# A change to a kernel

A Trainium2 kernel in raw Bass for eight cores. Each change is traced through the code before it is run; then its result is given, and at the end why.

## The inputs

From the reference program:

~~~python
kernel_name = 'mk_sandwich_d2_jaxref_1024_e2c6a9'
~~~

The reference program's inputs, by name, type and shape, before any split over the cores:

~~~text
L0_attn_x: float32 [8, 4096, 1024]
L0_attn_W: float32 [1024, 3072]
L0_ffn_w1: float32 [4096, 1024]
L0_ffn_b1: float32 [4096]
L0_ffn_w2: float32 [1024, 4096]
L0_ffn_b2: float32 [1024]
L0_ffn_gamma: float32 [1024]
L0_ffn_beta: float32 [1024]
L1_attn_wq: float32 [1024, 1024]
L1_attn_wk_down: float32 [1024, 64]
L1_attn_wv_down: float32 [1024, 64]
L1_attn_wk_up: float32 [32, 128]
L1_attn_wv_up: float32 [32, 128]
L1_attn_wo: float32 [1024, 1024]
L1_ffn_w1: float32 [4096, 1024]
L1_ffn_w2: float32 [1024, 4096]
~~~

## The kernel

This version passes the check below. Parts that the changes do not touch are left out, as marked.

~~~python
import contextlib
import numpy as np
import concourse.bass as bass
import concourse.mybir as mybir
from concourse.bass_utils import run_bass_kernel_spmd
F32 = mybir.dt.float32
BF16 = mybir.dt.bfloat16
F8 = mybir.dt.float8e4
U8 = mybir.dt.uint8
AF = mybir.ActivationFunctionType
ALU = mybir.AluOpType
AX = mybir.AxisListType
T = 4096
D = 1024
HID = 4096
NT = T // 128
NB = T // 512
EPS = 1e-5
NEG = -1.0e30
def set_dims(t):
    global T, NT, NB
    T, NT, NB = t, t // 128, t // 512
class MK:
    def __init__(self, phases=("l0a", "l0f", "l1"), debug=False):
        self.phases = phases
# ... lines 26 to 32 left out
        d["x"] = nc.dram_tensor("x", [T, D], F32, kind=ei).ap()
        d["wqkT0"] = nc.dram_tensor("wqkT0", [2 * D, D], F32, kind=ei).ap()
        d["wv0"] = nc.dram_tensor("wv0", [D, D], F32, kind=ei).ap()
        d["w1T_0"] = nc.dram_tensor("w1T_0", [D, HID], F32, kind=ei).ap()
        d["b1_0"] = nc.dram_tensor("b1_0", [HID], F32, kind=ei).ap()
        d["w2T_0"] = nc.dram_tensor("w2T_0", [HID, D], F32, kind=ei).ap()
        d["b2_0"] = nc.dram_tensor("b2_0", [D], F32, kind=ei).ap()
        d["gam0"] = nc.dram_tensor("gam0", [D], F32, kind=ei).ap()
        d["bet0"] = nc.dram_tensor("bet0", [D], F32, kind=ei).ap()
        d["wqT1"] = nc.dram_tensor("wqT1", [D, D], F32, kind=ei).ap()
        d["wkd1"] = nc.dram_tensor("wkd1", [D, 64], F32, kind=ei).ap()
        d["wvd1"] = nc.dram_tensor("wvd1", [D, 64], F32, kind=ei).ap()
        d["wkuT"] = nc.dram_tensor("wkuT", [128, 32], F32, kind=ei).ap()
        d["wvuT"] = nc.dram_tensor("wvuT", [128, 32], F32, kind=ei).ap()
        d["wo1"] = nc.dram_tensor("wo1", [D, D], F32, kind=ei).ap()
        d["w1T_1"] = nc.dram_tensor("w1T_1", [D, HID], F32, kind=ei).ap()
        d["w2T_1"] = nc.dram_tensor("w2T_1", [HID, D], F32, kind=ei).ap()
        for L in range(2):
            for k in (1, 2):
                d["wq%d_%d" % (k, L)] = nc.dram_tensor(
                    "wq%d_%d" % (k, L), [128, 8 * HID], U8).ap()
        d["out"] = nc.dram_tensor("out", [T, D], F32, kind=eo).ap()
        d["xres"] = nc.dram_tensor("xres", [T, D], F32,
                                   kind=eo if debug else "Internal").ap()
        self.d = d
        def sb(name, shape, dt, stack=None):
            return (stack or self._stack).enter_context(nc.sbuf_tensor(name, shape, dt))
        self.sb = sb
        def ps(name, shape, dt):
            return self._stack.enter_context(nc.psum_tensor(name, shape, dt))
# ... lines 63 to 65 left out
        self.magic = sb("magic", [128, 1], F32)
        self.nmagic = sb("nmagic", [128, 1], F32)
        self.onesq = sb("onesq", [128, 128], F32)
        self.neghalf = sb("neghalf", [128, 1], F32)
        self.wpart = [sb("wpart%d" % k, [128, 33], F32) for k in range(2)]
        self.sw = [sb("sw%d" % k, [128, 4], F32) for k in range(2)]
        self.q = {k: [] for k in ("sy", "v", "s", "t", "g")}
        self.psS = ps("psS", [128, 2048], F32)
        self.psO = ps("psO", [128, 1024], F32)
        self.psP = ps("psP", [128, 1024], F32)
        self.semh = {}
        for s in ("ld", "v", "s", "t", "g", "b", "xa0", "xa1", "pt0", "pt1",
                  "pt2", "pt3", "lb", "wr0", "wr1", "wr2", "xT0", "xT1", "hT0", "hT1", "fx0", "fx1",
                  "fx2", "fx3", "fx4", "fo0", "fo1", "ws0", "ws1", "ws2", "ws3",
                  "ax0", "ax1", "ax2", "ax3", "aT0", "aT1", "am0", "am1", "ao0", "ao1",
                  "az0", "az1", "bl0", "bl1", "bs0", "bs1", "w1c0", "w1c1", "w1c2", "w1c3",
                  "w2c"):
            self.semh[s] = self._stack.enter_context(nc.semaphore(s))
            self.cnt[s] = 0
        self.block = self._stack.enter_context(nc.Block())
    def mark(self, instr, s, n=None):
        if n is None:
            n = 1 if s in ("v", "s", "t", "g", "b") else 16
        self.cnt[s] += n
        instr.then_inc(self.semh[s], n)
        return self.cnt[s]
    def w(self, eng, s, v=None):
        eng.wait_ge(self.semh[s], self.cnt[s] if v is None else v)
    def barrier(self):
        blk, me = self.block, self
        @blk.sync
        def _(e):
            me.mark(e.nop(), "b")
        snap = dict(me.cnt)
        for sec in (blk.sync, blk.vector, blk.scalar, blk.tensor, blk.gpsimd):
            @sec
            def _(e):
                for s in me.semh:
                    e.wait_ge(me.semh[s], snap[s])
    def trans(self, te, out_ap, in_ap, start, stop):
        return te.matmul(out_ap, in_ap, self.identb[:], is_transpose=True,
                         start=start, stop=stop, skip_group_check=True)
    def build(self):
        self.setup_consts()
        if "l0a" in self.phases:
            self.l0_attn()
        if "l0f" in self.phases:
            self.ffn(0)
        if "l1" in self.phases:
            self.layer1()
        self.finish()
        self._stack.close()
        return self.nc
    def setup_consts(self):
        me, blk = self, self.block
# ... lines 121 to 148 left out
                            scalar2=1.5 * 2.0**23,
                            op0=ALU.mult, op1=ALU.add)
            v.drain()
            me.mark(v.tensor_scalar(out=me.nmagic[:], in0=me.magic[:],
                                    scalar1=-1.0, scalar2=None, op0=ALU.mult), "v")
        self.barrier()
    def l0_attn(self):
        me, d, put = self, self.d, self.put
        CW = min(1024, T)
        with contextlib.ExitStack() as outer:
            def sb(name, shape, dt, stack=outer):
                return self.sb("b_" + name, shape, dt, stack)
            xnT = sb("xnT", [128, NB, 8, 512], BF16)
            vres = sb("vres", [128, NT, D], BF16)
            mw = sb("mw", [128, 8, D], BF16)
            bn = [sb("bn%d" % k, [128, 12], F32) for k in range(2)]
            st = [sb("st%d" % k, [128, 8], F32) for k in range(4)]
            half = self.neghalf
            psA = [self.psS[:, 0:1024], self.psS[:, 1024:2048]]
# ... lines 168 to 170 left out
            def slot():
                k = a_n[0] % 2
                a_n[0] += 1
                return k, psA[k], psA_free[k]
            def pow_half(s, src, dst, tok):
                return put("g", lambda e: e.tensor_tensor(
                    out=s[:, dst:dst + 1], in0=s[:, src:src + 1], in1=half[:],
                    op=ALU.pow), [tok], "g")
            with contextlib.ExitStack() as ph:
# ... lines 180 to 200 left out
                def load_x(t):
                    x_ld[t] = put("sy", lambda e: e.dma_start(
                        out=xt[t % 4][:], in_=d["x"][t * 128:t * 128 + 128, :]),
                        [x_free.get(t - 4)], "ax%d" % (t % 4), 16)
# ... lines 205 to 265 left out
                AT = min(12, NT)
                mrdy = None
                for t in range(NT + 2):
# ... lines 269 to 272 left out
                    for _ in range(2 if t + 1 < AT else 16):
                        if wleft:
                            it = wleft.pop(0)
                            wqk_rdy = load_w(d["wqkT0"], it, wqk[:, it, :])
                    if t >= 2:
                        if t - 2 == AT - 2:
                            mrdy = fold()
                        v_rdy = values(t - 2)
                self.barrier_q()
            with contextlib.ExitStack() as ph:
                pp = [sb("pp%d" % k, [128, T], BF16, ph) for k in range(2)]
                pT = [sb("pT%d" % k, [128, CW // 128, 128], BF16, ph) for k in range(4)]
                zb = [sb("zb%d" % k, [128, D], BF16, ph) for k in range(2)]
                zT = [sb("zT%d" % k, [128, 8, 128], BF16, ph) for k in range(2)]
                xr = [sb("xr%d" % k, [128, D], F32, ph) for k in range(2)]
                yz = [sb("yz%d" % k, [128, D], F32, ph) for k in range(2)]
                ngm = [sb("ngm%d" % k, [128, 4], F32, ph) for k in range(2)]
                sm = [sb("sm%d" % k, [128, 4], F32, ph) for k in range(2)]
                fa = [sb("fa%d" % k, [128, 4], F32, ph) for k in range(2)]
                dn = [sb("dn%d" % k, [128, 8], F32, ph) for k in range(2)]
                NC = T // CW
                stg = [sb("stg%d" % k, [128, 1024], F32, ph) for k in range(2)]
                oq = [sb("oq%d" % k, [128, 1024], F8, ph) for k in range(2)]
                def one(mm, read, dep):
                    k, ps, fr = slot()
                    tok = put("t", lambda e: mm(e, ps), [fr, dep], "t")
                    psA_free[k] = read(ps, tok)
                bg = self.ternary(0, stg, oq, one)
                paid = [0.0]
                def background(cols):
                    paid[0] += 132.0 * cols / (T * (T + 128) // 256)
                    while paid[0] >= 1.0:
                        paid[0] -= 1.0
                        next(bg, None)
                z_rdy, zb_free, zT_free = {}, {}, {}
                pp_free, pT_free, pT_rdy = {}, [None] * 4, {}
                den_rdy, dn_free, fa_free = {}, {}, {}
                x_free, yz_free = {}, {}
                sv_free = {}
                pT_n = [0]
                def first(i):
                    return (128 * i) // CW
                def form_z(i):
                    k, ps, fr = slot()
                    B, c0 = i // 4, (i % 4) * 128
                    mm = None
                    for e2 in range(2):
                        for a in range(8):
                            mm = put("t", lambda e, e2=e2, a=a: e.matmul(
                                ps[:, e2 * 512:e2 * 512 + 512], xnT[:, B, a, c0:c0 + 128],
                                mw[:, a, e2 * 512:e2 * 512 + 512], start=(a == 0),
                                stop=(a == 7)), [fr], "t" if e2 == 1 and a == 7 else None)
                    p = i % 2
                    psA_free[k] = put("s", lambda e: e.activation(
                        out=zb[p][:], in_=ps, func=AF.Copy, bias=0.0, scale=1.0),
                        [mm, zb_free.get(i - 2)], "s")
                    z_rdy[i] = zb_free[i] = put("sy", lambda e: e.dma_start_transpose(
                        out=zT[p][:], in_=zb[p][:]), [psA_free[k], zT_free.get(i - 2)],
                        "hT%d" % p, 16)
                def scores(i, c):
                    k, ps, fr = slot()
                    p = i % 2
                    lo = max(128 * i, CW * c)
                    o0 = lo - CW * c
                    mm = None
                    for b in range(o0 // 512, CW // 512):
                        a = max(o0 - b * 512, 0)
                        B = (CW * c) // 512 + b
                        for dc in range(8):
                            last = dc == 7 and b == CW // 512 - 1
                            mm = put("t", lambda e, a=a, b=b, B=B, dc=dc: e.matmul(
                                ps[:, b * 512 + a:b * 512 + 512], zT[p][:, dc, :],
                                xnT[:, B, dc, a:512], start=(dc == 0), stop=(dc == 7)),
                                [fr, z_rdy[i]], "t" if last else None)
                    sc = ps[:, o0:CW]
                    tok = mm
                    if c == first(i):
                        tok = put("v", lambda e: e.tensor_tensor(
                            out=ps[:, o0:o0 + 128], in0=ps[:, o0:o0 + 128],
                            in1=me.amask[:], op=ALU.add), [mm], "v")
                        me.vdrain()
                    mx = put("v", lambda e: e.tensor_reduce(
                        out=ngm[p][:, c:c + 1], in_=sc, axis=AX.X, op=ALU.max,
                        negate=True), [tok, fa_free.get(i - 2)], "v")
                    row = pp[p][:, lo:CW * c + CW]
                    ex = put("s", lambda e: e.activation(
                        out=row, in_=sc, func=AF.Exp, bias=ngm[p][:, c:c + 1],
                        scale=1.0), [mx, pp_free.get(i - 2)], "s")
                    psA_free[k] = put("v", lambda e: e.scalar_tensor_tensor(
                        out=row, in0=sc, scalar=0.0, in1=row, op0=ALU.not_equal,
                        op1=ALU.mult, accum_out=sm[p][:, c:c + 1]),
                        [ex, sv_free.get(i - 2)], "v")
                    if c == NC - 1:
                        zT_free[i] = mm
                    background(CW * c + CW - lo)
                def weigh(i):
                    p, c0 = i % 2, first(i)
                    me.vdrain()
                    nm = put("v", lambda e: e.tensor_reduce(
                        out=dn[p][:, 0:1], in_=ngm[p][:, c0:NC], axis=AX.X, op=ALU.min),
                        [dn_free.get(i - 2)], "v")
                    fx = put("s", lambda e: e.activation(
                        out=fa[p][:, c0:NC], in_=ngm[p][:, c0:NC], func=AF.Exp,
                        bias=dn[p][:, 0:1], scale=-1.0), [nm], "s")
                    fa_free[i] = None
                    last = None
                    for c in range(c0, NC):
                        lo = max(128 * i, CW * c)
                        row = pp[p][:, lo:CW * c + CW]
                        n = pT_n[0] % 4
                        pT_n[0] += 1
                        rd = put("v", lambda e, row=row, c=c: e.tensor_scalar(
                            out=row, in0=row, scalar1=fa[p][:, c:c + 1], scalar2=None,
                            op0=ALU.mult), [fx], "v")
                        nk = (CW * c + CW - lo) // 128
                        last = put("sy", lambda e, row=row, n=n, nk=nk:
                                   e.dma_start_transpose(out=pT[n][:, 0:nk, :], in_=row),
                                   [rd, pT_free[n]], "pt%d" % n, 16)
                        pT_rdy[i, c] = (n, nk, last)
                    pp_free[i] = last
                    put("v", lambda e: e.tensor_tensor(
                        out=dn[p][:, 1:1 + NC - c0], in0=sm[p][:, c0:NC],
                        in1=fa[p][:, c0:NC], op=ALU.mult))
                    me.vdrain()
                    den_rdy[i] = put("v", lambda e: e.tensor_reduce(
                        out=dn[p][:, 5:6], in_=dn[p][:, 1:1 + NC - c0], axis=AX.X,
                        op=ALU.add), (), "v")
                    fa_free[i] = sv_free[i] = den_rdy[i]
                def product(i, c):
                    n, nk, tok = pT_rdy[i, c]
                    y = psB[i % 2]
                    j0 = (CW * c + CW) // 128 - nk
                    mm = None
                    for j in range(nk):
                        for e2 in range(2):
                            last = j == nk - 1 and e2 == 1
                            mm = put("t", lambda e, j=j, e2=e2: e.matmul(
                                y[:, e2 * 512:e2 * 512 + 512], pT[n][:, j, :],
                                vres[:, j0 + j, e2 * 512:e2 * 512 + 512],
                                start=(c == first(i) and j == 0),
                                stop=(c == NC - 1 and j == nk - 1)),
                                [tok, psB_free[i % 2]], "t" if last else None)
                    pT_free[n] = mm
                    return mm
                def finish_tile(i, mm):
                    k = i % 2
                    s, b, y, zz, dd = st[i % 4], bn[k], psB[k], yz[k], dn[k]
                    ldx = put("sy", lambda e: e.dma_start(
                        out=xr[k][:], in_=d["x"][i * 128:i * 128 + 128, :]),
                        [x_free.get(i - 2)], "xa%d" % k, 16)
                    for e2 in range(2):
                        put("v", lambda e, e2=e2: e.bn_stats(
                            out=b[:, e2 * 6:e2 * 6 + 6],
                            in_=y[:, e2 * 512:e2 * 512 + 512]),
                            [mm, psB_free[k]])
                    me.vdrain()
                    ag = put("v", lambda e: e.bn_aggr(out=s[:, 0:2], in_=b[:]), (), "v")
                    t1 = put("g", lambda e: e.tensor_tensor(
                        out=dd[:, 6:7], in0=dd[:, 5:6], in1=dd[:, 5:6], op=ALU.mult),
                        [den_rdy[i]], "g")
                    t1 = put("g", lambda e: e.tensor_scalar(
                        out=dd[:, 7:8], in0=dd[:, 6:7], scalar1=EPS, scalar2=None,
                        op0=ALU.mult), [t1], "g")
                    dn_free[i] = t1 = put("g", lambda e: e.tensor_tensor(
                        out=s[:, 2:3], in0=s[:, 1:2], in1=dd[:, 7:8], op=ALU.add),
                        [t1, ag], "g")
                    rs = pow_half(s, 2, 3, t1)
                    nb = put("g", lambda e: e.tensor_tensor(
                        out=s[:, 4:5], in0=s[:, 0:1], in1=s[:, 3:4], op=ALU.mult),
                        [rs], "g")
                    nb = put("g", lambda e: e.tensor_scalar(
                        out=s[:, 5:6], in0=s[:, 4:5], scalar1=-1.0, scalar2=None,
                        op0=ALU.mult), [nb], "g")
                    nz = put("s", lambda e: e.activation(
                        out=zz[:], in_=y, func=AF.Identity, bias=s[:, 5:6],
                        scale=s[:, 3:4]), [nb, yz_free.get(i - 2)], "s")
                    psB_free[k] = nz
                    ad = put("g", lambda e: e.tensor_tensor(
                        out=zz[:], in0=zz[:], in1=xr[k][:], op=ALU.add), [nz, ldx], "g")
                    x_free[i] = ad
                    yz_free[i] = put("sy", lambda e: e.dma_start(
                        out=d["xres"][i * 128:i * 128 + 128, :], in_=zz[:]), [ad],
                        "az%d" % k, 16)
                form_z(0)
                for c in range(NC):
                    scores(0, c)
                weigh(0)
                if NT > 1:
                    form_z(1)
                for i in range(NT):
                    if i + 2 < NT:
                        form_z(i + 2)
                    mm = None
                    for c in range(first(i), NC):
                        if i + 1 < NT and c >= first(i + 1):
                            scores(i + 1, c)
                        mm = product(i, c)
                    if i + 1 < NT:
                        weigh(i + 1)
                    finish_tile(i, mm)
                for _ in bg:
                    pass
                self.barrier_q()
    def layer1(self):
        me, d, put = self, self.d, self.put
        with contextlib.ExitStack() as ph:
            def sb(name, shape, dt, stack=ph):
                return self.sb("a_" + name, shape, dt, stack)
            w1q = sb("w1q", [128, 8, HID], F8)
            w2q = sb("w2q", [128, 32, D], F8)
            ph_inner = contextlib.ExitStack()
            def sbi(name, shape, dt):
                return sb(name, shape, dt, ph_inner)
            qz = [[sbi("qz%d_%d" % (k, g), [128, 4, 512], BF16) for g in range(2)]
                  for k in range(3)]
# ... lines 488 to 641 left out
            def ln_load(t):
                l_ld[t] = put("sy", lambda e: e.dma_start(
                    out=xl[t % 2][:], in_=d["xres"][t * 128:t * 128 + 128, :]),
                    [xl_free.get(t - 2)], "ax%d" % (t % 2), 16)
# ... lines 646 to 833 left out
            def av_step(i, j, p, ex):
                mm = None
                for g in range(2):
                    mm = put("t", lambda e, g=g: e.matmul(
                        acc, vz[:, j, g, :], pT[p][:, g * 512:g * 512 + 512],
                        start=(j == 0 and g == 0), stop=(j == i and g == 1)),
                        [ex[g], acc_free[0]], "t" if g == 1 else None)
                pT_free[p] = mm
                return mm
# ... lines 843 to 910 left out
            def drain_side():
                while side:
                    advance()
# ... lines 914 to 927 left out
            AHEAD = 6
# ... lines 929 to 944 left out
            for i, j in flat:
# ... lines 946 to 953 left out
                while done < want:
                    units[done]()
                    done += 1
                if prev is not None:
                    pi, pj, tok = prev
                    mm = av_step(pi, pj, *tok)
                    if pi == pj:
                        side.append(finish_tile(pi, mm))
                advance()
                prev = (i, j, cur)
                if j == i:
                    if i + 2 < NT:
                        side.append(finish_max(i + 2, nc_))
                    if (i + AHEAD) % 4 == 3 and i + AHEAD < NT:
                        project((i + AHEAD) // 4)
            pi, pj, tok = prev
            side.append(finish_tile(pi, av_step(pi, pj, *tok)))
            drain_side()
            self.ffn(1, (w1q, w2q, w1_rdy, w2_rdy), ph_inner)
    def put(self, eng, fn, waits=(), sem=None, n=1):
        tok = None
        if sem is not None:
            self.cnt[sem] += n
            tok = (sem, self.cnt[sem])
        self.q[eng].append((tuple(w for w in waits if w is not None), fn, sem, n))
        return tok
    def flush(self):
        blk = self.block
        for name, sec in (("sy", blk.sync), ("v", blk.vector), ("s", blk.scalar),
# ... lines 983 to 986 left out
            def _(e):
                for waits, fn, sem, n in todo:
# ... lines 989 to 993 left out
                    if sem is not None:
                        ins.then_inc(self.semh[sem], n)
    def vdrain(self):
        self.put("v", lambda e: e.drain())
    def ternary(self, L, stg, oq, one):
        d, put = self.d, self.put
        sw = self.sw[L]
        items = [(wi, ps, n) for wi in range(2) for ps in range(2) for n in range(32)]
        lds, sfree, stored, rdy = {}, {}, {}, {}
        def piece(wi, n):
            if wi == 0:
                return d["w1T_%d" % L][n // 4 * 128:n // 4 * 128 + 128,
                                       n % 4 * 1024:n % 4 * 1024 + 1024]
            return d["w2T_%d" % L][n * 128:n * 128 + 128, :]
        def load(m):
            wi, ps, n = items[m]
            lds[m] = put("s", lambda e: e.dma_start(out=stg[m % 2][:], in_=piece(wi, n)),
                         [sfree.get(m - 2)], "bl%d" % (m % 2), 16)
        load(0)
        load(1)
        for m, (wi, ps, n) in enumerate(items):
            k = m % 2
            part = self.wpart[wi]
            if ps == 0:
                sfree[m] = put("s", lambda e, k=k, n=n, part=part: e.activation(
                    out=stg[k][:], in_=stg[k][:], func=AF.Abs, bias=0.0, scale=1.0,
                    accum_out=part[:, n:n + 1]), [lds[m]], "s")
            else:
                rd = put("s", lambda e, k=k, wi=wi: e.activation(
                    out=stg[k][:], in_=stg[k][:], func=AF.Identity, bias=self.magic[:],
                    scale=sw[:, 2 * wi:2 * wi + 1]), [lds[m], rdy[wi]], "s")
                sfree[m] = put("s", lambda e, k=k: e.activation(
                    out=oq[k][:], in_=stg[k][:], func=AF.Sign, bias=self.nmagic[:],
                    scale=1.0, saturate=False), [rd, stored.get(m - 2)], "s")
                stored[m] = put("s", lambda e, k=k, wi=wi, n=n: e.dma_start(
                    out=d["wq%d_%d" % (wi + 1, L)][:, n * 1024:n * 1024 + 1024],
                    in_=oq[k][:].bitcast(U8)), [sfree[m]], "bs%d" % k, 16)
            if m + 2 < len(items):
                load(m + 2)
            if ps == 0 and n == 31:
                tot = put("v", lambda e, part=part: e.tensor_reduce(
                    out=part[:, 32:33], in_=part[:, 0:32], axis=AX.X, op=ALU.add),
                    [sfree[m]], "v")
                def mm(e, ps_, part=part):
                    return e.matmul(ps_[:, 0:1], self.onesq[:], part[:, 32:33],
                                    start=True, stop=True)
                def read(ps_, tok, wi=wi):
                    t = put("v", lambda e: e.tensor_scalar(
                        out=sw[:, 2 * wi + 1:2 * wi + 2], in0=ps_[:, 0:1],
                        scalar1=1.0 / (HID * D), scalar2=EPS, op0=ALU.mult, op1=ALU.max),
                        [tok], "v")
                    self.vdrain()
                    rdy[wi] = put("v", lambda e: e.reciprocal(
                        out=sw[:, 2 * wi:2 * wi + 1], in_=sw[:, 2 * wi + 1:2 * wi + 2]),
                        (), "v")
                    return t
                one(mm, read, tot)
            yield
    def ffn(self, L, held=None, before=None):
        me, d, put = self, self.d, self.put
        dst = d["xres"] if L == 0 else d["out"]
        NX = 5
        with contextlib.ExitStack() as ph:
            def sb(name, shape, dt):
                return self.sb("%s_%d" % (name, L), shape, dt, ph)
            sw = self.sw[L]
            if held is not None:
                self.barrier_q()
                before.close()
                w1q, w2q, w1_rdy, w2_rdy = held
            else:
                w1q = sb("w1q", [128, 8, HID], F8)
                w2q = sb("w2q", [128, 32, D], F8)
                w1_rdy = [put("sy", lambda e, c=c: e.dma_start(
                    out=w1q[:, :, c * 1024:c * 1024 + 1024].bitcast(U8),
                    in_=d["wq1_%d" % L].rearrange("p (c h) -> p c h", c=8)
                    [:, :, c * 1024:c * 1024 + 1024]), (), "w1c%d" % c, 16)
                    for c in range(4)]
            if L == 0:
                b1r = sb("b1r", [128, HID], F32)
                gar = sb("gar", [128, D], F32)
                ber = sb("ber", [128, D], F32)
                b2r = sb("b2r", [128, D], F32)
                brd = None
                for dest, name in ((b1r, "b1_0"), (gar, "gam0"), (ber, "bet0"),
                                   (b2r, "b2_0")):
                    brd = put("sy", lambda e, dest=dest, name=name: e.dma_start(
                        out=dest[:], in_=d[name].partition_broadcast(128)), (), "lb", 16)
            h = sb("h", [128, HID], F32)
            hq = [sb("hq%d" % k, [128, HID], BF16) for k in range(2)]
            hqT = [sb("hqT%d" % k, [128, 32, 128], BF16) for k in range(2)]
            xt = [sb("xt%d" % k, [128, D], F32) for k in range(NX)]
            y = sb("y", [128, D], F32)
            xq = [sb("xq%d" % k, [128, D], BF16) for k in range(2)]
            xqT = [sb("xqT%d" % k, [128, 8, 128], BF16) for k in range(2)]
            z = [sb("z%d" % k, [128, D], F32) for k in range(2)]
            bnx = [sb("bnx%d" % k, [128, 12], F32) for k in range(2)]
            bnz = [sb("bnz%d" % k, [128, 12], F32) for k in range(2)]
            st = [sb("st%d" % k, [128, 16], F32) for k in range(4)]
            zst = [sb("zst%d" % k, [128, 8], F32) for k in range(2)]
            ps1 = [self.psS[:, 0:1024], self.psS[:, 1024:2048]]
            ps2 = [self.psO[:, 0:1024], self.psP[:, 0:1024]]
            x_ld, x_free = {}, {}
            xqT_rdy, xq_free, xqT_free, rs1 = {}, {}, {}, {}
            hqT_rdy, hq_free, hqT_free = {}, {}, {}
            ps1_free, ps2_free = [None, None], [None, None]
            bg = None
            if L == 0:
                stg = [sb("stg%d" % k, [128, 1024], F32) for k in range(2)]
                oq = [sb("oq%d" % k, [128, 1024], F8) for k in range(2)]
                def one(mm, read, dep):
                    tok = put("t", lambda e: mm(e, ps1[0]), [ps1_free[0], dep], "t")
                    ps1_free[0] = read(ps1[0], tok)
                bg = self.ternary(1, stg, oq, one)
            h_free = [None]
            f2_done, z_free = {}, {}
            half = self.neghalf
            def load_x(t):
                x_ld[t] = put("sy", lambda e: e.dma_start(
                    out=xt[t % NX][:], in_=d["xres"][t * 128:t * 128 + 128, :]),
                    [x_free[t - NX]] if t >= NX else (), "fx%d" % (t % NX), 16)
            def front(t):
                x, s, bn = xt[t % NX], st[t % 4], bnx[t % 2]
                put("v", lambda e: e.bn_stats(out=bn[:, 0:6], in_=x[:, 0:512]), [x_ld[t]])
                put("v", lambda e: e.bn_stats(out=bn[:, 6:12], in_=x[:, 512:1024]))
                me.vdrain()
                agg = put("v", lambda e: e.bn_aggr(out=s[:, 0:2], in_=bn[:]), (), "v")
                t1 = put("g", lambda e: e.tensor_scalar(
                    out=s[:, 2:3], in0=s[:, 1:2], scalar1=EPS, scalar2=None, op0=ALU.add),
                    [agg], "g")
                t1 = put("g", lambda e: e.tensor_tensor(
                    out=s[:, 3:4], in0=s[:, 2:3], in1=half[:], op=ALU.pow), [t1], "g")
                if L == 0:
                    t1 = put("g", lambda e: e.tensor_tensor(
                        out=s[:, 4:5], in0=s[:, 3:4], in1=s[:, 3:4], op=ALU.mult), [t1], "g")
                    t1 = put("g", lambda e: e.tensor_tensor(
                        out=s[:, 4:5], in0=s[:, 4:5], in1=s[:, 1:2], op=ALU.mult), [t1], "g")
                    t1 = put("g", lambda e: e.tensor_scalar(
                        out=s[:, 4:5], in0=s[:, 4:5], scalar1=EPS, scalar2=None,
                        op0=ALU.add), [t1], "g")
                    t1 = put("g", lambda e: e.tensor_tensor(
                        out=s[:, 5:6], in0=s[:, 4:5], in1=half[:], op=ALU.pow), [t1], "g")
                    t1 = put("g", lambda e: e.tensor_tensor(
                        out=s[:, 3:4], in0=s[:, 3:4], in1=s[:, 5:6], op=ALU.mult), [t1], "g")
                nrm = put("v", lambda e: e.tensor_scalar(
                    out=y[:], in0=x[:], scalar1=s[:, 0:1], scalar2=s[:, 3:4],
                    op0=ALU.subtract, op1=ALU.mult), [t1], "v")
                if L == 0:
                    t2 = put("g", lambda e: e.tensor_tensor(
                        out=y[:], in0=y[:], in1=gar[:], op=ALU.mult), [nrm, brd], "g")
                    t2 = put("g", lambda e: e.tensor_tensor(
                        out=y[:], in0=y[:], in1=ber[:], op=ALU.add), [t2], "g")
                else:
                    t2 = nrm
                return t2
            def quant_x(t, rdy):
                s = st[t % 4]
                put("v", lambda e: e.tensor_reduce(
                    out=s[:, 6:7], in_=y[:], axis=AX.X, op=ALU.max,
                    apply_absolute_value=True), [rdy])
                me.vdrain()
                put("v", lambda e: e.tensor_scalar(
                    out=s[:, 7:8], in0=s[:, 6:7], scalar1=EPS, scalar2=1.0 / 127.0,
                    op0=ALU.max, op1=ALU.mult))
                me.vdrain()
                put("v", lambda e: e.reciprocal(out=s[:, 8:9], in_=s[:, 7:8]))
                rs1[t] = put("v", lambda e: e.tensor_scalar(
                    out=s[:, 9:10], in0=s[:, 7:8], scalar1=sw[:, 1:2], scalar2=None,
                    op0=ALU.mult), (), "v")
                me.vdrain()
                put("v", lambda e: e.tensor_scalar(
                    out=y[:], in0=y[:], scalar1=s[:, 8:9], scalar2=me.magic[:],
                    op0=ALU.mult, op1=ALU.add))
                me.vdrain()
                k = t % 2
                qd = put("v", lambda e: e.tensor_scalar(
                    out=xq[k][:], in0=y[:], scalar1=me.magic[:], scalar2=127.0,
                    op0=ALU.subtract, op1=ALU.min), [xq_free.get(t - 2)], "v")
                xqT_rdy[t] = xq_free[t] = put("sy", lambda e: e.dma_start_transpose(
                    out=xqT[k][:], in_=xq[k][:]), [qd, xqT_free.get(t - 2)],
                    "xT%d" % k, 16)
            def ffn1_chunk(t, c):
                k, p, s = t % 2, c % 2, st[t % 4]
                ps = ps1[p]
                mm = None
                for half_ in range(2):
                    for dc in range(8):
                        last = half_ == 1 and dc == 7
                        mm = put("t", lambda e, half_=half_, dc=dc: e.matmul(
                            ps[:, half_ * 512:half_ * 512 + 512], xqT[k][:, dc, :],
                            w1q[:, dc, c * 1024 + half_ * 512:
                                c * 1024 + half_ * 512 + 512],
                            start=(dc == 0), stop=(dc == 7)),
                            [xqT_rdy[t], ps1_free[p], w1_rdy[c]], "t" if last else None)
                if c == 3:
                    xqT_free[t] = mm
                hs = h[:, c * 1024:c * 1024 + 1024]
                if L == 0:
                    b = put("v", lambda e: e.scalar_tensor_tensor(
                        out=hs, in0=ps, scalar=s[:, 9:10],
                        in1=b1r[:, c * 1024:c * 1024 + 1024], op0=ALU.mult,
                        op1=ALU.add), [mm, h_free[0]], "v")
                    ps1_free[p] = b
                    return put("s", lambda e: e.activation(
                        out=hs, in_=hs, func=AF.Gelu, bias=0.0, scale=1.0), [b], "s")
                ps1_free[p] = put("s", lambda e: e.activation(
                    out=hs, in_=ps, func=AF.Gelu, bias=0.0, scale=s[:, 9:10]),
                    [mm, rs1[t], h_free[0]], "s")
                return ps1_free[p]
            def quant_h(t, gel):
                s, k = st[t % 4], t % 2
                put("v", lambda e: e.tensor_reduce(
                    out=s[:, 10:11], in_=h[:], axis=AX.X, op=ALU.max,
                    apply_absolute_value=True), [gel])
                me.vdrain()
                put("v", lambda e: e.tensor_scalar(
                    out=s[:, 11:12], in0=s[:, 10:11], scalar1=EPS, scalar2=1.0 / 127.0,
                    op0=ALU.max, op1=ALU.mult))
                me.vdrain()
                put("v", lambda e: e.reciprocal(out=s[:, 12:13], in_=s[:, 11:12]))
                put("v", lambda e: e.tensor_scalar(
                    out=s[:, 13:14], in0=s[:, 11:12], scalar1=sw[:, 3:4], scalar2=None,
                    op0=ALU.mult))
                me.vdrain()
                put("v", lambda e: e.tensor_scalar(
                    out=h[:], in0=h[:], scalar1=s[:, 12:13], scalar2=me.magic[:],
                    op0=ALU.mult, op1=ALU.add))
                me.vdrain()
                qd = put("v", lambda e: e.tensor_scalar(
                    out=hq[k][:], in0=h[:], scalar1=me.magic[:], scalar2=127.0,
                    op0=ALU.subtract, op1=ALU.min), [hq_free.get(t - 2)], "v")
                h_free[0] = qd
                hqT_rdy[t] = hq_free[t] = put("sy", lambda e: e.dma_start_transpose(
                    out=hqT[k][:], in_=hq[k][:]), [qd, hqT_free.get(t - 2)],
                    "hT%d" % k, 16)
            def ffn2(t):
                k = t % 2
                mm = None
                for hc in range(32):
                    for e2 in range(2):
                        last = hc == 31 and e2 == 1
                        mm = put("t", lambda e, hc=hc, e2=e2: e.matmul(
                            ps2[k][:, e2 * 512:e2 * 512 + 512], hqT[k][:, hc, :],
                            w2q[:, hc, e2 * 512:e2 * 512 + 512],
                            start=(hc == 0), stop=(hc == 31)),
                            [hqT_rdy[t], ps2_free[k], w2_rdy], "t" if last else None)
                f2_done[t] = hqT_free[t] = mm
            def epilogue(t):
# ... lines 1242 to 1261 left out
                return t1
            def finish_tile(t, rstd):
                k = t % 2
                zz, zs, x = z[k], zst[k], xt[t % NX]
                nz = put("v", lambda e: e.tensor_scalar(
                    out=zz[:], in0=zz[:], scalar1=zs[:, 0:1], scalar2=zs[:, 3:4],
                    op0=ALU.subtract, op1=ALU.mult), [rstd], "v")
                ad = put("g", lambda e: e.tensor_tensor(
                    out=zz[:], in0=zz[:], in1=x[:], op=ALU.add), [nz], "g")
                x_free[t] = ad
                z_free[t] = put("sy", lambda e: e.dma_start(
                    out=dst[t * 128:t * 128 + 128, :], in_=zz[:]), [ad], "fo%d" % k, 16)
            for t in range(3):
                load_x(t)
            if held is None:
                w2_rdy = put("sy", lambda e: e.dma_start(
                    out=w2q[:].rearrange("p c h -> p (c h)").bitcast(U8),
                    in_=d["wq2_%d" % L]), (), "w2c", 16)
            for t in range(2):
                quant_x(t, front(t))
            for t in range(NT + 2):
                gel = rstd = rdy = None
                for c in range(4):
                    if t < NT:
                        gel = ffn1_chunk(t, c)
                    for _ in range(-(-32 // NT)):
                        if bg is not None:
                            next(bg, None)
                    if c == 0 and t >= 2:
                        rstd = epilogue(t - 2)
                    if c == 1 and t + 2 < NT:
                        rdy = front(t + 2)
                    if c == 2 and t >= 2:
                        finish_tile(t - 2, rstd)
                if t >= 1 and t - 1 < NT:
                    ffn2(t - 1)
                if t < NT:
                    quant_h(t, gel)
                if t + 2 < NT:
                    quant_x(t + 2, rdy)
                if t + 3 < NT:
                    load_x(t + 3)
            if bg is not None:
                for _ in bg:
                    pass
            self.barrier_q()
    def barrier_q(self):
        self.flush()
        self.barrier()
    def finish(self):
        me, blk = self, self.block
        snap = dict(me.cnt)
        @blk.sync
        def _(sy):
            for s in me.semh:
                sy.wait_ge(me.semh[s], snap[s])
def build_program(phases=("l0a", "l0f", "l1"), debug=False):
    return MK(phases, debug).build()
def _in_maps(kw):
# ... lines 1321 to 1344 left out
~~~

## The check

Each version is built for the chip and then run in the instruction-level simulator with its race detector on. The run must end, and the outputs must be finite and agree with the reference within bounds. A version can fail by a data race, a semaphore race, a deadlock, NaN or inf, wrong values, a read of memory that it has not written, or a refusal by the build. The simulator fills memory that was never written with NaN and refuses most reads of bytes that still belong to an earlier tile.

## Change 1, to the kernel above

~~~diff
--- before.py
+++ after.py
@@ -69,13 +69,14 @@
         self.neghalf = sb("neghalf", [128, 1], F32)
         self.wpart = [sb("wpart%d" % k, [128, 33], F32) for k in range(2)]
         self.sw = [sb("sw%d" % k, [128, 4], F32) for k in range(2)]
+        self.tern_rdy = {}
         self.q = {k: [] for k in ("sy", "v", "s", "t", "g")}
         self.psS = ps("psS", [128, 2048], F32)
         self.psO = ps("psO", [128, 1024], F32)
         self.psP = ps("psP", [128, 1024], F32)
         self.semh = {}
         for s in ("ld", "v", "s", "t", "g", "b", "xa0", "xa1", "pt0", "pt1",
-                  "pt2", "pt3", "lb", "wr0", "wr1", "wr2", "xT0", "xT1", "hT0", "hT1", "fx0", "fx1",
+                  "pt2", "pt3", "pt4", "lb", "wr0", "wr1", "wr2", "xT0", "xT1", "hT0", "hT1", "fx0", "fx1",
                   "fx2", "fx3", "fx4", "fo0", "fo1", "ws0", "ws1", "ws2", "ws3",
                   "ax0", "ax1", "ax2", "ax3", "aT0", "aT1", "am0", "am1", "ao0", "ao1",
                   "az0", "az1", "bl0", "bl1", "bs0", "bs1", "w1c0", "w1c1", "w1c2", "w1c3",
@@ -107,10 +108,13 @@
                          start=start, stop=stop, skip_group_check=True)
     def build(self):
         self.setup_consts()
-        if "l0a" in self.phases:
-            self.l0_attn()
-        if "l0f" in self.phases:
-            self.ffn(0)
+        with contextlib.ExitStack() as ph:
+            big = self.sb("big", [128, 32768], BF16, ph)
+            w8 = big[:].bitcast(F8)
+            w1q = w8[:, 0:32768].rearrange("p (c h) -> p c h", c=8)
+            w2q = w8[:, 32768:65536].rearrange("p (c h) -> p c h", c=32)
+            w1_rdy = self.l0_attn(big, w1q)
+            self.ffn(0, (w1q, w2q, w1_rdy, None))
         if "l1" in self.phases:
             self.layer1()
         self.finish()
@@ -152,13 +156,13 @@
             me.mark(v.tensor_scalar(out=me.nmagic[:], in0=me.magic[:],
                                     scalar1=-1.0, scalar2=None, op0=ALU.mult), "v")
         self.barrier()
-    def l0_attn(self):
+    def l0_attn(self, big, w1q):
         me, d, put = self, self.d, self.put
         CW = min(1024, T)
         with contextlib.ExitStack() as outer:
             def sb(name, shape, dt, stack=outer):
                 return self.sb("b_" + name, shape, dt, stack)
-            xnT = sb("xnT", [128, NB, 8, 512], BF16)
+            xnT = big[:, 0:NB * 4096].rearrange("p (b c k) -> p b c k", b=NB, c=8)
             vres = sb("vres", [128, NT, D], BF16)
             mw = sb("mw", [128, 8, D], BF16)
             bn = [sb("bn%d" % k, [128, 12], F32) for k in range(2)]
@@ -281,7 +285,7 @@
                 self.barrier_q()
             with contextlib.ExitStack() as ph:
                 pp = [sb("pp%d" % k, [128, T], BF16, ph) for k in range(2)]
-                pT = [sb("pT%d" % k, [128, CW // 128, 128], BF16, ph) for k in range(4)]
+                pT = [sb("pT%d" % k, [128, CW // 128, 128], BF16, ph) for k in range(5)]
                 zb = [sb("zb%d" % k, [128, D], BF16, ph) for k in range(2)]
                 zT = [sb("zT%d" % k, [128, 8, 128], BF16, ph) for k in range(2)]
                 xr = [sb("xr%d" % k, [128, D], F32, ph) for k in range(2)]
@@ -305,11 +309,24 @@
                         paid[0] -= 1.0
                         next(bg, None)
                 z_rdy, zb_free, zT_free = {}, {}, {}
-                pp_free, pT_free, pT_rdy = {}, [None] * 4, {}
+                pp_free, pT_free, pT_rdy = {}, [None] * 5, {}
                 den_rdy, dn_free, fa_free = {}, {}, {}
                 x_free, yz_free = {}, {}
                 sv_free = {}
                 pT_n = [0]
+                later = [0]
+                w1_rdy = []
+                HALF = min(16, NT)
+                def load_w1(c):
+                    w1_rdy.append(put("sy", lambda e: e.dma_start(
+                        out=w1q[:, :, c * 1024:c * 1024 + 1024].bitcast(U8),
+                        in_=d["wq1_0"].rearrange("p (c h) -> p c h", c=8)
+                        [:, :, c * 1024:c * 1024 + 1024]),
+                        [zT_free[HALF - 1]] + self.tern_rdy[0, 0], "w1c%d" % c, 16))
+                def weigh_next(i):
+                    weigh(i)
+                    background(later[0])
+                    later[0] = 0
                 def first(i):
                     return (128 * i) // CW
                 def form_z(i):
@@ -364,7 +381,9 @@
                         [ex, sv_free.get(i - 2)], "v")
                     if c == NC - 1:
                         zT_free[i] = mm
-                    background(CW * c + CW - lo)
+                        later[0] += CW * c + CW - lo
+                    else:
+                        background(CW * c + CW - lo)
                 def weigh(i):
                     p, c0 = i % 2, first(i)
                     me.vdrain()
@@ -379,7 +398,7 @@
                     for c in range(c0, NC):
                         lo = max(128 * i, CW * c)
                         row = pp[p][:, lo:CW * c + CW]
-                        n = pT_n[0] % 4
+                        n = pT_n[0] % 5
                         pT_n[0] += 1
                         rd = put("v", lambda e, row=row, c=c: e.tensor_scalar(
                             out=row, in0=row, scalar1=fa[p][:, c:c + 1], scalar2=None,
@@ -456,23 +475,33 @@
                 form_z(0)
                 for c in range(NC):
                     scores(0, c)
-                weigh(0)
+                weigh_next(0)
                 if NT > 1:
                     form_z(1)
                 for i in range(NT):
                     if i + 2 < NT:
                         form_z(i + 2)
+                    if i > HALF and i % 2 and len(w1_rdy) < 4:
+                        load_w1(len(w1_rdy))
                     mm = None
+                    left = []
                     for c in range(first(i), NC):
                         if i + 1 < NT and c >= first(i + 1):
                             scores(i + 1, c)
+                        left.append(c)
+                        if len(left) > 1:
+                            mm = product(i, left.pop(0))
+                    if i + 1 < NT:
+                        weigh_next(i + 1)
+                    for c in left:
                         mm = product(i, c)
-                    if i + 1 < NT:
-                        weigh(i + 1)
                     finish_tile(i, mm)
                 for _ in bg:
                     pass
+                while len(w1_rdy) < 4:
+                    load_w1(len(w1_rdy))
                 self.barrier_q()
+                return w1_rdy
     def layer1(self):
         me, d, put = self, self.d, self.put
         with contextlib.ExitStack() as ph:
@@ -969,7 +998,7 @@
             pi, pj, tok = prev
             side.append(finish_tile(pi, av_step(pi, pj, *tok)))
             drain_side()
-            self.ffn(1, (w1q, w2q, w1_rdy, w2_rdy), ph_inner)
+            self.ffn(1, (w1q[:], w2q[:], w1_rdy, w2_rdy), ph_inner)
     def put(self, eng, fn, waits=(), sem=None, n=1):
         tok = None
         if sem is not None:
@@ -1028,6 +1057,8 @@
                 stored[m] = put("s", lambda e, k=k, wi=wi, n=n: e.dma_start(
                     out=d["wq%d_%d" % (wi + 1, L)][:, n * 1024:n * 1024 + 1024],
                     in_=oq[k][:].bitcast(U8)), [sfree[m]], "bs%d" % k, 16)
+            if ps == 1 and n == 31:
+                self.tern_rdy[L, wi] = [stored[m], stored[m - 1]]
             if m + 2 < len(items):
                 load(m + 2)
             if ps == 0 and n == 31:
@@ -1057,28 +1088,10 @@
             def sb(name, shape, dt):
                 return self.sb("%s_%d" % (name, L), shape, dt, ph)
             sw = self.sw[L]
-            if held is not None:
+            w1q, w2q, w1_rdy, w2_rdy = held
+            if before is not None:
                 self.barrier_q()
                 before.close()
-                w1q, w2q, w1_rdy, w2_rdy = held
-            else:
-                w1q = sb("w1q", [128, 8, HID], F8)
-                w2q = sb("w2q", [128, 32, D], F8)
-                w1_rdy = [put("sy", lambda e, c=c: e.dma_start(
-                    out=w1q[:, :, c * 1024:c * 1024 + 1024].bitcast(U8),
-                    in_=d["wq1_%d" % L].rearrange("p (c h) -> p c h", c=8)
-                    [:, :, c * 1024:c * 1024 + 1024]), (), "w1c%d" % c, 16)
-                    for c in range(4)]
-            if L == 0:
-                b1r = sb("b1r", [128, HID], F32)
-                gar = sb("gar", [128, D], F32)
-                ber = sb("ber", [128, D], F32)
-                b2r = sb("b2r", [128, D], F32)
-                brd = None
-                for dest, name in ((b1r, "b1_0"), (gar, "gam0"), (ber, "bet0"),
-                                   (b2r, "b2_0")):
-                    brd = put("sy", lambda e, dest=dest, name=name: e.dma_start(
-                        out=dest[:], in_=d[name].partition_broadcast(128)), (), "lb", 16)
             h = sb("h", [128, HID], F32)
             hq = [sb("hq%d" % k, [128, HID], BF16) for k in range(2)]
             hqT = [sb("hqT%d" % k, [128, 32, 128], BF16) for k in range(2)]
@@ -1089,7 +1102,7 @@
             z = [sb("z%d" % k, [128, D], F32) for k in range(2)]
             bnx = [sb("bnx%d" % k, [128, 12], F32) for k in range(2)]
             bnz = [sb("bnz%d" % k, [128, 12], F32) for k in range(2)]
-            st = [sb("st%d" % k, [128, 16], F32) for k in range(4)]
+            st = [sb("st%d" % k, [128, 24], F32) for k in range(4)]
             zst = [sb("zst%d" % k, [128, 8], F32) for k in range(2)]
             ps1 = [self.psS[:, 0:1024], self.psS[:, 1024:2048]]
             ps2 = [self.psO[:, 0:1024], self.psP[:, 0:1024]]
@@ -1140,7 +1153,7 @@
                     op0=ALU.subtract, op1=ALU.mult), [t1], "v")
                 if L == 0:
                     t2 = put("g", lambda e: e.tensor_tensor(
-                        out=y[:], in0=y[:], in1=gar[:], op=ALU.mult), [nrm, brd], "g")
+                        out=y[:], in0=y[:], in1=gar[:], op=ALU.mult), [nrm, brd["b2_0"]], "g")
                     t2 = put("g", lambda e: e.tensor_tensor(
                         out=y[:], in0=y[:], in1=ber[:], op=ALU.add), [t2], "g")
                 else:
@@ -1194,17 +1207,25 @@
                         in1=b1r[:, c * 1024:c * 1024 + 1024], op0=ALU.mult,
                         op1=ALU.add), [mm, h_free[0]], "v")
                     ps1_free[p] = b
-                    return put("s", lambda e: e.activation(
+                    g_ = put("s", lambda e: e.activation(
                         out=hs, in_=hs, func=AF.Gelu, bias=0.0, scale=1.0), [b], "s")
-                ps1_free[p] = put("s", lambda e: e.activation(
-                    out=hs, in_=ps, func=AF.Gelu, bias=0.0, scale=s[:, 9:10]),
-                    [mm, rs1[t], h_free[0]], "s")
-                return ps1_free[p]
-            def quant_h(t, gel):
+                else:
+                    g_ = ps1_free[p] = put("s", lambda e: e.activation(
+                        out=hs, in_=ps, func=AF.Gelu, bias=0.0, scale=s[:, 9:10]),
+                        [mm, rs1[t], h_free[0]], "s")
+                gelus[t, c] = g_
+            gelus = {}
+            def h_max(t, c):
+                put("v", lambda e: e.tensor_reduce(
+                    out=st[t % 4][:, 16 + c:17 + c], in_=h[:, c * 1024:c * 1024 + 1024],
+                    axis=AX.X, op=ALU.max, apply_absolute_value=True), [gelus[t, c]])
+            def quant_h(t):
                 s, k = st[t % 4], t % 2
+                for c in (2, 3):
+                    h_max(t, c)
+                me.vdrain()
                 put("v", lambda e: e.tensor_reduce(
-                    out=s[:, 10:11], in_=h[:], axis=AX.X, op=ALU.max,
-                    apply_absolute_value=True), [gel])
+                    out=s[:, 10:11], in_=s[:, 16:20], axis=AX.X, op=ALU.max))
                 me.vdrain()
                 put("v", lambda e: e.tensor_scalar(
                     out=s[:, 11:12], in0=s[:, 10:11], scalar1=EPS, scalar2=1.0 / 127.0,
@@ -1273,30 +1294,42 @@
                     out=dst[t * 128:t * 128 + 128, :], in_=zz[:]), [ad], "fo%d" % k, 16)
             for t in range(3):
                 load_x(t)
-            if held is None:
+            if L == 0:
+                b1r = sb("b1r", [128, HID], F32)
+                gar = sb("gar", [128, D], F32)
+                ber = sb("ber", [128, D], F32)
+                b2r = sb("b2r", [128, D], F32)
+                brd = {}
+                for dest, name in ((gar, "gam0"), (ber, "bet0"), (b1r, "b1_0"),
+                                   (b2r, "b2_0")):
+                    brd[name] = put("sy", lambda e, dest=dest, name=name: e.dma_start(
+                        out=dest[:], in_=d[name].partition_broadcast(128)), (), "lb", 16)
+            if w2_rdy is None:
                 w2_rdy = put("sy", lambda e: e.dma_start(
-                    out=w2q[:].rearrange("p c h -> p (c h)").bitcast(U8),
+                    out=w2q.rearrange("p c h -> p (c h)").bitcast(U8),
                     in_=d["wq2_%d" % L]), (), "w2c", 16)
             for t in range(2):
                 quant_x(t, front(t))
             for t in range(NT + 2):
-                gel = rstd = rdy = None
+                rstd = rdy = None
                 for c in range(4):
                     if t < NT:
-                        gel = ffn1_chunk(t, c)
-                    for _ in range(-(-32 // NT)):
-                        if bg is not None:
-                            next(bg, None)
+                        ffn1_chunk(t, c)
                     if c == 0 and t >= 2:
                         rstd = epilogue(t - 2)
                     if c == 1 and t + 2 < NT:
                         rdy = front(t + 2)
+                    if c >= 2 and t < NT:
+                        h_max(t, c - 2)
                     if c == 2 and t >= 2:
                         finish_tile(t - 2, rstd)
+                for _ in range(4 * -(-32 // NT)):
+                    if bg is not None:
+                        next(bg, None)
                 if t >= 1 and t - 1 < NT:
                     ffn2(t - 1)
                 if t < NT:
-                    quant_h(t, gel)
+                    quant_h(t)
                 if t + 2 < NT:
                     quant_x(t + 2, rdy)
                 if t + 3 < NT:
~~~

### Trace

**Step 1. The hunks.**
- `tern_rdy` dict and semaphore `pt4` are added.
- `build`: `big` [128, 32768] BF16 (65536 B per partition); `w1q` is its bytes 0–32767, `w2q` bytes 32768–65535. The phase conditions around layer 0 go.
- `l0_attn`: `xnT` becomes a view of `big`; `pT` gets 5 slots.
- New `load_w1`, `weigh_next`, `later`; the last chunk's `background` call moves after `weigh`.
- Main loop: one product is held back until after `weigh(i + 1)`.
- `layer1` passes `w1q[:]`, `w2q[:]`; `ternary` records its last two store tokens.
- `ffn`: the `w1q` load is removed, the bias loads move later, `brd` is a dict, and `st` is 24 wide.
- `h_max` splits the maximum of `h` into four; `bg` steps move after the c loop.

**Step 2. Do the views name the right bytes?** NB = 8 gives `xnT` 8*8*512 = 32768 BF16 elements, all of `big`. Block B takes 8192 bytes, so `w1q` covers B = 0..3 (tiles 0–15) and `w2q` covers B = 4..7. The 65536 F8 elements split exactly as 8*4096 and 32*1024. The last dimension stays contiguous. The partition dimension leads, as the Trainium skill's SBUF page requires.

**Step 3. Can `load_w1` overwrite `xnT` that is still needed?** `form_z(i)` reads B = i//4. `scores(i, c)` starts at `lo = max(128 * i, CW * c)`. For i = 15, c = 1: o0 = 896, b = 1, a = 384, B = 3. For i = 16 the first block is B = 4. So B = 0..3 is last read by `scores(15, ...)`. The load waits for `zT_free[HALF - 1]` = `zT_free[15]`, the token of the final matmul of `scores(15, 3)`. The TensorE page states that matmuls complete in program order, so that token covers every earlier reader. Matmuls still running touch bytes from 32768 up, which the load does not write.

**Step 4. Is `tern_rdy[0, 0]` present when first read?** The first `load_w1` is put at i = 17. Scores 0..17 supply 18*4096 - 128*153 = 54144 columns. The divisor is 4096*4224//256 = 67584, so about 105 steps are paid. Item 63 (wi 0, ps 1, n 31) is the 64th step, so the key exists. The list holds `bs1` and `bs0` tokens.

**Step 5. Do those tokens cover all 32 stores of `wq1_0`?** Within this pass each Sign waits for `stored.get(m - 2)`, so each parity's stores are consecutive and its last token covers it. Item 97 reuses `bs1`, and `stored.get(95)` is None. Could it fill the count of 256 early? Before its store, the scalar queue waits for many loads, including those of items 64–97, and for `rdy[1]`, which depends on those of items 64–95. That is no explicit wait on store 63, and the DMA page gives no completion order by queue alone. The completion increment is, however, a strongly ordered write landing after all earlier writes of that SDMA engine across its queues. Stores and loads have 128 partitions, hence k = 16, on the same engines. Load 65 or later, issued after store 63 and fully waited for through `lds`, therefore places store 63's writes before item 97. The count cannot be met early.

**Step 6. Five slots of `pT`.** `weigh(0)` takes slots 0–3. In iteration 0, products c = 0, 1, 2 are put and c = 3 (slot 3) is held. `weigh(1)` takes 4, 0, 1, 2: slot 4 has never been used and the others have `pT_free` from products already put. Iteration 1 starts with slots 4, 0, 1, 2 and holds back slot 2; `weigh(2)` takes 3, 4, 0, 1, all consumed. At i = 7, c = 3 is held and `weigh(8)` needs three slots. At i = 31 only c = 3 exists and no weigh follows; the tail loop issues it and sets `mm`. Each slot has its own semaphore, `pt4` included.

**Step 7. Was `pp` protected by the old product order?** `pp_free` names only the last transpose. Earlier transposes of row i-1 are covered because `product(i - 1, *)` waits for each. All of those, the held one included, are put on TensorE before `scores(i + 1, ...)`, whose `mm` leads to the exp writing the same buffer. Accumulation order remains ascending in c, with `start` at the first chunk and `stop` at the last.

**Step 8. The delayed background.** `scores` sets `psA_free[k]` before `later` grows, and `one` takes its own slot through `slot()`. `weigh` begins with `me.vdrain()`, so `ngm` and `sm` from VectorE have settled. Every token used comes from an earlier `put`, which rules out a cycle of waits in the printed code.

**Step 9. Space in the second attention phase.** `big` 65536, `vres` 65536, `mw` 16384, `pp` 16384, `pT` 10240, `zb` 4096, `zT` 4096, `xr` 8192, `yz` 8192, `stg` 8192, `oq` 2048: 208896 B. Small tiles: `bn` 96, `st` 128, `ngm`, `sm`, `fa` 96, `dn` 64 make 384. Printed constants: 12 + 512 + 264 + 32 = 820. The sum is 210100 against about 208 KiB, leaving about 2,700 B. `identb` and `amask` sit in omitted lines; at 128 columns they would take 256 and 512 B. The remainder of those lines cannot be totalled. Rounding small tiles to 32 B adds about 300 B. No overflow follows from the printed lines.

**Step 10. The removed waits and moved loads in `ffn`.** `l0_attn` ends in `self.barrier_q()`, which waits for every semaphore, so new tiles and the `w2q` load follow all former users and the `wq2_0` stores. `before is None` therefore drops no needed barrier for L = 0; for L = 1 it is still taken. `brd["b2_0"]` is the fourth `lb` token, the full sum of all four broadcasts. `b1r` is read after `mm`, behind `xqT_rdy`, `qd` and the GpSimd op that waited for that sum. `epilogue` is left out. The bias tiles are closures assigned before the first call.

**Step 11. The split maximum.** At c = 2 `h_max(t, 0)` runs, at c = 3 `h_max(t, 1)`, then `quant_h` adds 2 and 3. Each waits for `gelus[t, c]`, already stored. They write columns 16–19 of `st`, now 24 wide. A drain precedes the read of `s[:, 16:20]`; another precedes use of column 10. The next tile's write of `h` waits for `h_free[0]`, a later VectorE token. Absolute maxima are nonnegative, so the plain final max is equal to the old one.

**Step 12. `bg` in `ffn`.** `one` uses `ps1[0]` with `ps1_free[0]`, left by chunk c = 2, and the next chunk 0 waits for its replacement. 34 trips of 4 steps exhaust 128 items.

**Step 13. Weighing.** No fault was reached. The riskiest new access is the early `w1q` DMA into live `xnT` storage, closed by `[zT_free[HALF - 1]] + self.tern_rdy[0, 0]`. The space margin is the remaining uncertainty. The forecast is that the version passes.

Verdict before the run: it passes the check (chance of passing: 85 in 100).

### Result

The version passed the check. It also gave the right result on a Trainium2 chip.

## Why change 1 passed

A near version failed with a data race:

~~~text
RaceCondition: Single-core race (core 0)
WRITE(b_pT3) without proper synchronization with prior op READ(b_pT3) which is PE instruction #866, but this WRITE is only synchronized with PE instructions through #864. The current op is SDMA packets on HWDGE queue of SP (qSPDynamicHW) engines 0,1,2,3,4,5,6,7,8,9,10,11,12,13,14,15 (#98 on engine 0).
Prior Instruction I-4766 :  PE Matmult out=[dt.float32@psO_set+512:[[1024, 128], [1, 512]]] in=[dt.bfloat16@b_vres_set+25088:[[32768, 128], [1, 512]], dt.bfloat16@b_pT3_set:[[1024, 128], [1, 128]]] start_tensor_calc=False stop_tensor_calc=False tile_size=(128, 128) tile_position=(0, 0) 
[cut]
~~~

From that version to this one:

~~~diff
--- before.py
+++ after.py
@@ -77,5 +77,5 @@
         self.semh = {}
         for s in ("ld", "v", "s", "t", "g", "b", "xa0", "xa1", "pt0", "pt1",
-                  "pt2", "pt3", "lb", "wr0", "wr1", "wr2", "xT0", "xT1", "hT0", "hT1", "fx0", "fx1",
+                  "pt2", "pt3", "pt4", "lb", "wr0", "wr1", "wr2", "xT0", "xT1", "hT0", "hT1", "fx0", "fx1",
                   "fx2", "fx3", "fx4", "fo0", "fo1", "ws0", "ws1", "ws2", "ws3",
                   "ax0", "ax1", "ax2", "ax3", "aT0", "aT1", "am0", "am1", "ao0", "ao1",
@@ -286,5 +286,5 @@
             with contextlib.ExitStack() as ph:
                 pp = [sb("pp%d" % k, [128, T], BF16, ph) for k in range(2)]
-                pT = [sb("pT%d" % k, [128, CW // 128, 128], BF16, ph) for k in range(4)]
+                pT = [sb("pT%d" % k, [128, CW // 128, 128], BF16, ph) for k in range(5)]
                 zb = [sb("zb%d" % k, [128, D], BF16, ph) for k in range(2)]
                 zT = [sb("zT%d" % k, [128, 8, 128], BF16, ph) for k in range(2)]
@@ -310,5 +310,5 @@
                         next(bg, None)
                 z_rdy, zb_free, zT_free = {}, {}, {}
-                pp_free, pT_free, pT_rdy = {}, [None] * 4, {}
+                pp_free, pT_free, pT_rdy = {}, [None] * 5, {}
                 den_rdy, dn_free, fa_free = {}, {}, {}
                 x_free, yz_free = {}, {}
@@ -399,5 +399,5 @@
                         lo = max(128 * i, CW * c)
                         row = pp[p][:, lo:CW * c + CW]
-                        n = pT_n[0] % 4
+                        n = pT_n[0] % 5
                         pT_n[0] += 1
                         rd = put("v", lambda e, row=row, c=c: e.tensor_scalar(
~~~

The easiest place to break is the ring of `pT` slots, since one product is now held back until after `weigh_next(i + 1)`. Up to four transposed chunks of the next tile are issued while one chunk of the current tile is unread, so five slots are needed. With `n = pT_n[0] % 5`, tile 0 uses 0–3, its chunk 3 is held in slot 3, and `weigh(1)` takes 4, 0, 1, 2; three of these carry `pT_free` tokens of products already put and slot 4 is new.

With `% 4`, `weigh(1)` would reach slot 3 while `pT_free[3]` is still None, because `product(0, 3)` is put later. The message names that pair of accesses: the SP queue's DMA writes `b_pT3`, and matmul #866 reads it with `b_vres_set+25088`, which is 24*1024 + 512, the first block of chunk 3, `e2` = 1. That this is tile 0 is likely. Sync through #864 fits the wait on slot 2's product, likely the last one before the held product. The deciding rule comes from the code: a slot's free token must cover its last reader when the overwriting DMA is put. The lines that differ are the slot count, its modulus, the free list and `pt4`.

The trace in hindsight. Step 6 decided it: it ran the five-slot ring and showed that no transpose takes the held slot. The trace ranked the early `w1q` load as riskiest, while the near run broke in the ring, which step 6 had closed. The pass settles the space doubt of step 9, where 210100 B recounts correctly against about 208 KiB and the constants in left-out lines could not be summed, and the first attention phase, which was not totalled. Step 10 rests in part on the left-out `epilogue`. Step 5's order argument agrees with the DMA page on strongly ordered increments.

To carry over. When a consumer is held back past the producer of the next tile, count the slots live at once (held plus newly issued) and check that each slot's free token already covers its last reader when the next write is put.
